# A change to a kernel

A Trainium2 kernel in raw Bass. Each change is traced through the code before it is run; then its result is given, and at the end why.

## The inputs

The reference program's inputs, by name, type and shape:

~~~text
L0_attn_x: float32 [4, 512, 128]
L0_attn_w_qkv: float32 [384, 128]
L0_attn_b_qkv: float32 [384]
L0_attn_w_out: float32 [128, 128]
L0_attn_b_out: float32 [128]
L0_ffn_Wg: float32 [128, 8]
L0_ffn_W1: float32 [8, 128, 256]
L0_ffn_b1: float32 [8, 256]
L0_ffn_W2: float32 [8, 256, 128]
L0_ffn_b2: float32 [8, 128]
L0_c: float32 [4, 128]
L0_wmod: float32 [128, 768]
L1_attn_Wq: float32 [128, 128]
L1_attn_Wk: float32 [128, 128]
L1_attn_Wv: float32 [128, 128]
L1_attn_Wo: float32 [128, 128]
L1_attn_bo: float32 [128]
L1_attn_betas: float32 [1, 4, 1, 1]
L1_attn_mem: float32 [4, 32, 32]
L1_attn_z: float32 [4, 32, 1]
L1_ffn_Wqkv: float32 [6, 128, 3072]
L1_ffn_q_scale: float32 [6, 64]
L1_ffn_k_scale: float32 [6, 64]
L1_ffn_Wo: float32 [6, 1024, 128]
L1_ffn_ln_g: float32 [6, 128]
L1_ffn_ln_b: float32 [6, 128]
L1_ffn_W1: float32 [6, 128, 682]
L1_ffn_b1: float32 [6, 682]
L1_ffn_W2: float32 [6, 341, 128]
L1_ffn_b2: float32 [6, 128]
L1_c: float32 [4, 128]
L1_wmod: float32 [128, 768]
~~~

## The kernel

This version passes the check below. Parts that the changes do not touch are left out, as marked.

~~~python
import math
from contextlib import ExitStack
import numpy as np
import concourse.bass as bass
from concourse import mybir
F32 = mybir.dt.float32
F32R = mybir.dt.float32r
BF16 = mybir.dt.bfloat16
ALU = mybir.AluOpType
ACT = mybir.ActivationFunctionType
AX = mybir.AxisListType
P = 128
B = 4
S = 512
T = S // P
EPS = 1e-5
BIG = -1e30
# ... lines 18 to 20 left out
DEPTH, HL, DL, WIN = 6, 16, 64, 32
INNER = HL * DL
PAIRS = HL // 2
DI = int(P * 4 * 2 / 3)
CH = [(0, P), (P, P), (2 * P, DI - 2 * P)]
FFC = len(CH)
GW = 32
G = P // GW
# ... lines 29 to 31 left out
def shape_constants():
# ... lines 33 to 36 left out
    alibi = np.where(d <= 0, d, BIG).astype(f)
    causal = np.where(d <= 0, 0.0, BIG).astype(f)
# ... lines 39 to 42 left out
    first = ok & ~((p[:, None] < WIN) & (j < WIN))
    wmask = np.stack([np.where(ok, 0.0, BIG), np.where(first, 0.0, BIG)], 1).astype(f)
    half = np.arange(0, DL, 2, dtype=f)
# ... lines 46 to 50 left out
    power = (t - S // 2) / f(WIN // 2)
# ... lines 52 to 63 left out
class Chain:
    def __init__(self, eng, sem, base=0):
        self.eng, self.sem, self.base, self.n = eng, sem, base, 0
# ... lines 67 to 69 left out
    def mark(self, ins):
        ins.then_inc(self.sem, 1)
        self.n += 1
    def settle(self):
        self.eng.wait_ge(self.sem, self.base + self.n)
DVE_A = 64
def build(nc, ins, out):
    ctx = ExitStack()
# ... lines 78 to 89 stand in the diff
        rot = sb("rot", [P, 4, T, DL])
        rev = sb("rev", [P, T, NE])
# ... lines 92 to 100 left out
        cw = sb("cw", [P, 3, 2, B])
        modT = sb("modT", [P, B, NMOD])
        gsgn = sb("gsgn", [P, B, NMOD])
        gneg = sb("gneg", [P, B, NMOD])
# ... lines 105 to 111 stand in the diff
        qks = sb("qks", [P, 2, DEPTH, DL])
        lcol = sb("lcol", [P, DEPTH, 9])
        lcur = sb("lcur", [P, 9])
        rtab = sb("rtab", [P, 4, T, DL])
# ... lines 116 to 128 stand in the diff
        Qm = nc.alloc_sbuf_tensor_at("Qm", [P, 2, S], F32R, offset=slab_at + 8 * G * S)
        ARENA = 27504
        arena = sb("arena", [P, ARENA])
        class Area:
            def __init__(self):
                self.at = 0
# ... lines 135 to 169 left out
        wmod = setup.take(2, 6 * P)
        rt = a.take(12, T * NE)
# ... lines 172 to 178 stand in the diff
        ss = a.take(2, 2 * HL).rearrange("p k (h u) -> p k h u", u=2)
        rr = a.take(2, HL)
        Vt = a.take(T, INNER)
        qT = a.take(PAIRS, P)
        kT = a.take(PAIRS, WIN + S)
# ... lines 184 to 191 left out
        fa = a.take(FFC, S)
        V2 = slab[:, 0:G * INNER].rearrange("p (b w f) -> p b w f", b=2, w=G)
        On = slab[:, G * INNER:(G + 1) * INNER]
        pj = ctx.enter_context(nc.psum_tensor("pj", [P, 2, S], F32))
        tr = ctx.enter_context(nc.psum_tensor("tr", [P, 2, S], F32))
        sc = ctx.enter_context(nc.psum_tensor("sc", [P, 2, S], F32))
        oo = ctx.enter_context(nc.psum_tensor("oo", [P, 2, S], F32))
# ... lines 199 to 204 left out
        ld_q, ld_k, ld_v, ld_wo, ld_ff = sem("ld_q"), sem("ld_k"), sem("ld_v"), sem("ld_wo"), sem("ld_ff")
        st_out = sem("st_out")
        dve_c, pool_c = sem("dve_c"), sem("pool_c")
        zeroed, passed = sem("zeroed"), sem("passed")
# ... lines 209 to 225 left out
        lg_mm, lg_sub, lg_exp, routed, s_tr, s_ev = (
            sem("lg_mm"), sem("lg_sub"), sem("lg_exp"), sem("routed"), sem("s_tr"), sem("s_ev"))
# ... lines 228 to 234 stand in the diff
            sem("qk_tr"), sem("qk_cp"), sem("sc_mm"), sem("t_sub"), sem("e_exp"), sem("ri_ok"))
        e_tr, on_ok, on_tr = sem("e_tr"), sem("on_ok"), sem("on_tr")
        v2_in = (sem("v2_even"), sem("v2_odd"))
        pt_cp, o_mm, o_cp, wo_mm, y_att, xs_f = (
            sem("pt_cp"), sem("o_mm"), sem("o_cp"), sem("wo_mm"), sem("y_att"), sem("xs_f"))
        w1_mm, gelu_ev, ff_ev, w2_mm, y_ff = (
            sem("w1_mm"), sem("gelu_ev"), sem("ff_ev"), sem("w2_mm"), sem("y_ff"))
        lnb_in, lnb_var, lnb_rstd, lnb_norm, lnb_back, lnb_out = (
            sem("lnb_in"), sem("lnb_var"), sem("lnb_rstd"), sem("lnb_norm"), sem("lnb_back"), sem("lnb_out"))
        wmask_ok = sem("wmask_ok")
        lc_ok = sem("lc_ok")
# ... lines 246 to 250 left out
        LNB = (lnb_in, lnb_var, lnb_rstd, lnb_norm, lnb_back, lnb_out, lnb_bn, lnb_ag)
        LNA_BANKS = [(tr[:, 0], tr[:, 1]) if i in (0, 7) else (sc[:, 1], oo[:, 1]) if i in (3, 4)
# ... lines 253 to 258 stand in the diff
                eng.wait_ge(s_, v_)
        def apart(eng):
            eng.sem_inc(passed, 1)
        block = ctx.enter_context(nc.Block())
        N_CONST = []
# ... lines 264 to 288 stand in the diff
                sp.dma_start(dst, src, allow_slow_non_contiguous=True).then_inc((ld_const, ld_late)[late], 16)
                N_CONST.append(late)
            load(ident[:, :], ins["ident"])
# ... lines 292 to 299 left out
            sp.wait_ge(zeroed, 1)
            for j in range(2):
                for c in range(3):
                    load(bst[c * GW:(c + 1) * GW, 0, j, :],
                         ins["L0_attn_b_qkv"][j * P:(j + 1) * P].rearrange("(g r) -> r g", g=G))
            load(bv[:, :], ins["L0_attn_b_qkv"][2 * P:3 * P].partition_broadcast(P))
# ... lines 306 to 312 stand in the diff
                sp.dma_start(xtok, x_v[bass.ds(b, 1)].rearrange("a p t k -> (a p) t k")).then_inc(ld_x, 16)
            load_x(0)
            load(wg[:, :], ins["L0_ffn_Wg"], 1)
            load(mw1, ins["L0_ffn_W1"].rearrange("e k h -> k e h"), 1)
            load(mw2, ins["L0_ffn_W2"].rearrange("e (c k) n -> k e c n", c=2), 1)
            for c in range(2):
                load(mb1[:, :, c], ins["L0_ffn_b1"][:, c * P:(c + 1) * P].rearrange("e k -> k e"), 1)
# ... lines 320 to 326 stand in the diff
                load(memz[h * D1:(h + 1) * D1, P + h:P + h + 1], ins["L1_attn_z"][h], 1)
            load(wmask[:, :, :], ins["wmask"], 1)
            load(rot[:, :, :, :], ins["rot"], 1)
# ... lines 330 to 333 left out
            for k, (o, n) in enumerate(CH):
                for part_ in range(2):
                    load(lcol[0:n, :, 3 + 3 * part_ + k],
                         ins["L1_ffn_b1"][:, part_ * DI + o:part_ * DI + o + n].rearrange("l k -> k l"), 1)
# ... lines 338 to 350 stand in the diff
                sp.dma_start(wo[:, :, :], w_v[bass.ds(l, 1)].rearrange("a k p n -> (a k) p n")
                             ).then_inc(ld_wo, 16)
            def ff_weights(l):
                wait(sp, w2_mm, l * B)
                apart(sp)
                sp.dma_start(w1[:, :], ins["L1_ffn_W1"][bass.ds(l, 1)].rearrange("a k n -> (a k) n")
                             ).then_inc(ld_ff, 16)
                for k, (o, n) in enumerate(CH):
                    sp.dma_start(w2[0:n, k, :],
                                 ins["L1_ffn_W2"][bass.ds(l, 1), o:o + n, :].rearrange("a k n -> (a k) n")
                                 ).then_inc(ld_ff, 16)
            def windows(g, t):
                sp.wait_ge(v_cp, g * 2 + 2)
                apart(sp)
                wait(sp, o_mm, g - 1)
                apart(sp)
                for u in range(2):
                    f = slice(u * S, (u + 1) * S)
                    for w in range(1, G):
                        sp.dma_start(V2[u * DL:(u + 1) * DL, t % 2, w, :],
                                     Vt[(w - 1) * WIN:(w + 1) * WIN, t, f]).then_inc(v2_in[t % 2], 16)
                    sp.dma_start(V2[u * DL + WIN:(u + 1) * DL, t % 2, 0, :], Vt[0:WIN, t, f]
                                 ).then_inc(v2_in[t % 2], 16)
                    if t > 0:
# ... lines 375 to 391 stand in the diff
            run_slots(sp, slot)
            out_v = out.rearrange("b (t p) k -> b p t k", p=P)
            with sp.Fori(0, B) as b:
                sp.wait_ge(f_cp, b + 1)
                sp.dma_start(out_v[bass.ds(b, 1)].rearrange("a p t k -> (a p) t k"), xn[:, :, :]
                             ).then_inc(st_out, 16)
            sp.wait_ge(st_out, 16 * B)
# ... lines 399 to 404 left out
        def _(pe):
            def mm(o, l, r, start=True, stop=True, **k):
                return nc.tensor.matmul(o, l, r, start=start, stop=stop, **k)
            def tp(o, i):
                return nc.tensor.transpose(o, i, ident[0:i.shape[0], 0:i.shape[0]])
            def norm_in(sems, bank, src):
                for t in range(T):
                    last = tp(bank[:, t * P:(t + 1) * P], src[:, t * P:(t + 1) * P])
                last.then_inc(sems[0], 1)
            def norm_back(sems, bank, k):
                pe.wait_ge(sems[3], k + 1)
                for t in range(T):
                    last = tp(bank[:, t * P:(t + 1) * P], xn[:, t, :])
                last.then_inc(sems[4], 1)
# ... lines 419 to 579 left out
            def project(g, t, c):
                if c < 2:
# ... lines 582 to 588 stand in the diff
                    pr = 4 * (j % 2) + u
                    last = tp(tr[:, j % 2, u * P:(u + 1) * P], ra[:, t % 2, j // 2, pr * P:(pr + 1) * P])
# ... lines 591 to 596 left out
            def turn_out(g, j):
                pe.wait_ge(on_ok, g + 1)
# ... lines 599 to 602 left out
            def window_scores(g, t, u):
                pe.wait_ge(qk_cp, g * 4 + 4)
                wait(pe, t_sub, g)
# ... lines 606 to 616 left out
            def values(n, g, t):
# ... lines 618 to 620 left out
                wait(pe, on_ok, g)
# ... lines 622 to 630 left out
            def ff_up(m, k):
                o, w = CH[k]
# ... lines 633 to 651 stand in the diff
                    for j in range(2):
                        if c_:
                            pe.wait_ge(qk_cp, g * 4 - 4 + j + 1)
                        else:
                            pe.wait_ge(o_cp, g * 2 - 6 + j + 1)
                        turn_probs(g - 2, j)
                def turn_q():
                    for j in range(2):
                        if isinstance(g, int) and g == 2:
                            pe.wait_ge(qk_cp, 2 + j + 1)
                        wait(pe, o_cp, g * 2 - 6 + j + 1)
                        turn(g - 1, t - 1, j)
                def turn_k():
                    for j in range(2):
                        if d_:
                            pe.wait_ge(pt_cp, g * 2 - 4 + j + 1)
                        else:
                            pe.wait_ge(qk_cp, g * 4 - 4 + j + 1)
                        turn(g - 1, t - 1, 2 + j)
                def out_():
                    for j in range(2):
                        if c_:
# ... lines 674 to 752 stand in the diff
            with pe.Fori(0, B) as b:
                pe.wait_ge(x_fin, b + 1)
# ... lines 755 to 759 left out
        def _(ve):
            v = nc.vector
            def ln_stats(sems, bank, k):
                ve.wait_ge(sems[0], k + 1)
                for t in range(T):
                    last = v.bn_stats(stats[:, t, :], bank[:, t * P:(t + 1) * P])
                last.then_inc(sems[6], 1)
                ve.wait_ge(sems[6], k + 1)
                apart(ve)
                for t in range(T):
                    last = v.bn_aggr(mv[:, t, :], stats[:, t, :])
                last.then_inc(sems[7], 1)
                ve.wait_ge(sems[7], k + 1)
                v.tensor_scalar(rstd[:, :], mv[:, :, 1], EPS, None, ALU.add).then_inc(sems[1], 1)
            def ln_apply(sems, bank, k):
                ve.wait_ge(sems[2], k + 1)
                for t in range(T):
                    last = v.tensor_scalar(xn[:, t, :], bank[:, t * P:(t + 1) * P], mv[:, t, 0:1],
                                           rstd[:, t:t + 1], ALU.subtract, ALU.mult)
                last.then_inc(sems[3], 1)
# ... lines 780 to 1012 left out
            def clamp(g, k):
                ve.wait_ge(ss_ok, g * 4 + 2 * k + 2)
                wait(ve, qk_rdy, g * 2 - 2 + k + 1)
                apart(ve)
                v.tensor_reduce(rr[:, k, :], ss[:, k, :, :], AX.X, ALU.max).then_inc(r_ok, 1)
            def soft1(g):
# ... lines 1019 to 1022 left out
                v.tensor_tensor(Tm.rearrange("p (a u) b -> p u a b", u=2),
                                sc[:, :, :].rearrange("p u (a b) -> p u a b", b=2 * WIN),
                                mx.rearrange("p (u a) -> p u a", u=2).unsqueeze(3)
                                .broadcast_to([P, 2, PAIRS, 2 * WIN]), ALU.subtract).then_inc(t_sub, 1)
            def soft2(g):
                ve.wait_ge(e_exp, g + 1)
                v.tensor_reduce(sm, Ex, AX.X, ALU.add).then_inc(sm_ok, 1)
                ve.wait_ge(sm_ok, g + 1)
                v.reciprocal(ri, sm).then_inc(ri_ok, 1)
            def weighted(g):
                ve.wait_ge(ri_ok, g + 1)
                wait(ve, on_tr, g * 2)
                ve.wait_ge(o_mm, g + 1)
                apart(ve)
                v.tensor_tensor(On.rearrange("p (a u d) -> p u a d", u=2, d=DL),
# ... lines 1038 to 1043 stand in the diff
                    v.tensor_tensor(rtab[:, 2 * k], rot[:, 2 * k], qv.broadcast_to([P, T, DL]), ALU.mult)
                    for u in range(2):
                        h_ = slice(u * DL // 2, (u + 1) * DL // 2)
                        o_ = slice((1 - u) * DL // 2, (2 - u) * DL // 2)
                        last = v.tensor_tensor(rtab[:, 2 * k + 1, :, h_], rot[:, 2 * k + 1, :, h_],
                                               qks[:, k, bass.ds(l, 1), o_].broadcast_to([P, T, DL // 2]),
                                               ALU.mult)
                last.then_inc(tabs, 1)
                ve.wait_ge(tabs, l + 1)
                apart(ve)
            def ff_gate(m, k):
                w = CH[k][1]
                ve.wait_ge(gelu_ev, m * FFC + k + 1)
# ... lines 1057 to 1115 stand in the diff
                ch = Chain(ve, dve_c, b * 2 + dve_setup + B // 2 * DVE_A)
                wait(ve, f_tr, b)
                ch.do(v.tensor_copy(mcur[:, 0:1, :], modT[:, bass.ds(b, 1), :]))
                ch.do(v.tensor_scalar(tmp[:, :], YT[:, bass.ds(b * S, S)], mcur[:, 0, 6 + GB:7 + GB], None,
                                      ALU.mult))
                v.tensor_tensor(xcur[:, 0, :], XT[:, bass.ds(b * S, S)], tmp[:, :], ALU.add).then_inc(x_fin, 1)
                ve.wait_ge(f_tr, b + 1)
                wait(ve, st_out, b * 16)
# ... lines 1124 to 1128 left out
        def _(ac):
            def act(o, i, f, **k):
                return nc.scalar.activation(o, i, f, **k)
# ... lines 1132 to 1134 left out
            def ln_finish(sems, bank, k, scale, bias, dst):
                ac.wait_ge(sems[4], k + 1)
                act(dst, bank, ACT.Identity, scale=scale, bias=bias).then_inc(sems[5], 1)
            def norm_end(p, i):
                c_, s_ = LN_COLS[i // 2]
# ... lines 1140 to 1148 left out
            def attention(p, k, u_):
# ... lines 1150 to 1193 left out
                act(oTs, tr[:, 0], ACT.Copy).then_inc(of_ev, 1)
# ... lines 1195 to 1208 left out
            with ac.Fori(0, B // 2) as p:
                ac.wait_ge(mod_cur, p + 1)
                norm_end(p, 0)
                for k in range(2):
                    attention(p, k, 0)
                    attention(p, k, 1)
                    if k == 0:
                        ac.wait_ge(ld_late, n_late)
                        experts(p, 0)
# ... lines 1218 to 1229 stand in the diff
            def copy_v(g, t, c):
                ac.wait_ge(pj_mm, g * 6 + c + 5)
                act(Vt[:, t, :].rearrange("p (u a d) -> p a u d", u=2, d=DL)[:, 4 * c:4 * c + 4],
                    pj[:, c].rearrange("p (a u d) -> p a u d", u=2, d=DL), ACT.Copy).then_inc(v_cp, 1)
            def take_qk_part(g, t, j):
# ... lines 1235 to 1238 left out
                act(dst, src, ACT.Copy).then_inc(qk_cp, 1)
            def take_probs(g, j):
                ac.wait_ge(e_tr, g * 2 + j + 1)
                if j == 0:
                    wait(ac, o_mm, g)
                act(PT[:, 4 * j:4 * j + 4, :], tr[:, j].rearrange("p (a b) -> p a b", b=P), ACT.Copy
                    ).then_inc(pt_cp, 1)
            def take_out(g, t, j):
                ac.wait_ge(on_tr, g * 2 + j + 1)
                act(oT[:, 4 * j:4 * j + 4, t * P:(t + 1) * P], tr[:, j].rearrange("p (a b) -> p a b", b=P),
                    ACT.Copy).then_inc(o_cp, 1)
            def gelu(m, k):
                w = CH[k][1]
# ... lines 1252 to 1263 stand in the diff
                    ac.wait_ge(t_sub, g)
                    wait(ac, e_tr, g * 2 - 2)
# ... lines 1266 to 1279 stand in the diff
                    square(g, 1)
# ... lines 1281 to 1328 stand in the diff
            p_ = nc.gpsimd
            ch = Chain(gp, pool_c)
            p_.memset(bst[:, :, :, :], 0.0).then_inc(zeroed, 1)
            p_.memset(memz[:, :], 0.0).then_inc(zeroed, 1)
            p_.memset(lcol[:, :, :], 0.0).then_inc(zeroed, 1)
            ch.do(p_.memset(half_neg[:, :], -0.5))
            gp.wait_ge(ld_const, n_const)
            def power(sems, k):
                gp.wait_ge(sems[1], k + 1)
                p_.tensor_tensor(rstd[:, :], rstd[:, :], half_neg[:, 0:T], ALU.pow).then_inc(sems[2], 1)
            def mask_heads(p, u_):
                b, hb, sbs, gb, ab, li = places(p, 0, u_)
                for h in range(H0):
# ... lines 1342 to 1344 left out
                    gp.wait_ge(st_lo, ab * 2 * G + 2 * g_ + 1)
                    if h >= 2:
                        gp.wait_ge(scores, (hb + h - 1) * T)
# ... lines 1348 to 1350 left out
            with gp.Fori(0, B // 2) as p:
                power(LNA, p * 8)
                mask_heads(p, 0)
                mask_heads(p, 1)
# ... lines 1355 to 1361 stand in the diff
                gp.wait_ge(rot_ev, g * 4 + 2 * k + 2)
                r_ = ra[:, t % 2, k, :]
                p_.tensor_tensor(r_, r_, rb[:, k, :], ALU.add).then_inc(sum_ok, 1)
                gp.wait_ge(r_ok, g * 2 + k + 1)
                p_.tensor_tensor(rr[:, k, :], rr[:, k, :], half_neg[:, 0:HL], ALU.pow).then_inc(pow_ok, 1)
                gp.wait_ge(sum_ok, g * 2 + k + 1)
                gp.wait_ge(pow_ok, g * 2 + k + 1)
# ... lines 1369 to 1382 stand in the diff
        'L1_attn_Wv', 'L1_attn_Wo', 'L1_attn_bo', 'L1_attn_betas', 'L1_attn_mem', 'L1_attn_z',
        'L1_ffn_Wqkv', 'L1_ffn_q_scale', 'L1_ffn_k_scale', 'L1_ffn_Wo', 'L1_ffn_ln_g', 'L1_ffn_ln_b',
# ... lines 1385 to 1398 left out
~~~

## The check

Each version is built for the chip and then run in the instruction-level simulator with its race detector on. The run must end, and the outputs must be finite and agree with the reference within bounds. A version can fail by a data race, a semaphore race, a deadlock, NaN or inf, wrong values, a read of memory that it has not written, or a refusal by the build. The simulator fills memory that was never written with NaN and refuses most reads of bytes that still belong to an earlier tile.

## Change 1, to the kernel above

~~~diff
--- before.py
+++ after.py
@@ -78,12 +78,15 @@
     with ctx:
         def sb(name, shape, dt=F32):
             return ctx.enter_context(nc.sbuf_tensor(name, shape, dt))
+        def here():
+            return (nc.sbuf_base + 31) // 32 * 32
         def sem(name):
             return ctx.enter_context(nc.semaphore(name))
         ident = sb("ident", [P, P])
         identb = sb("identb", [P, P], BF16)
-        alibi = sb("alibi", [P, S])
-        causal = sb("causal", [P, S])
+        biases_at = here()
+        biases = sb("biases", [P, 2, S])
+        alibi, causal = biases[:, 0, :], biases[:, 1, :]
         hm = sb("hm", [P, GW // D0])
         wmask = sb("wmask", [P, 2, 2 * WIN])
         wmaskb = sb("wmaskb", [P, 2, 2 * WIN], BF16)
@@ -105,7 +108,11 @@
         mcur = sb("mcur", [P, 2, NMOD])
         memz = sb("memz", [P, P + H1])
         beta = sb("beta", [P, 3, H1])
-        wqkv = sb("wqkv", [P, 3 * INNER])
+        wqkv_at = here()
+        wqkv = sb("wqkv", [P, 3, INNER])
+        w_lo = nc.alloc_sbuf_tensor_at("w_lo", [P, 3, INNER], F32R, offset=wqkv_at)
+        w_hi = (sb("wq_hi", [P, INNER], F32R), sb("wk_hi", [P, INNER], F32R),
+                nc.alloc_sbuf_tensor_at("wv_hi", [P, INNER], F32R, offset=biases_at))
         wo = sb("wo", [P, PAIRS, P])
         w1 = sb("w1", [P, 2 * DI])
         w2 = sb("w2", [P, FFC, P])
@@ -116,13 +123,17 @@
         XT = sb("XT", [P, B * S])
         YT = sb("YT", [P, B * S])
         xcur = sb("xcur", [P, 2, S])
+        hT_at = here()
         hT = sb("hT", [P, 2, S])
+        xs_lo = nc.alloc_sbuf_tensor_at("xs_lo", [P, S], F32R, offset=hT_at + 4 * S)
         xn = sb("xn", [P, T, P])
         stats = sb("stats", [P, T, 6])
         mv = sb("mv", [P, T, 2])
         rstd = sb("rstd", [P, T])
+        tmp_at = here()
         tmp = sb("tmp", [P, S])
-        slab_at = nc.sbuf_base
+        xs_hi = nc.alloc_sbuf_tensor_at("xs_hi", [P, S], F32R, offset=tmp_at)
+        slab_at = here()
         slab = sb("slab", [P, (2 * G + 2) * S])
         Qst = nc.alloc_sbuf_tensor_at("Qst", [P, G, S], F32R, offset=slab_at)
         Kst = nc.alloc_sbuf_tensor_at("Kst", [P, G, S], F32R, offset=slab_at + 4 * G * S)
@@ -172,7 +183,7 @@
         rs4 = a.take(6, T)
         sT = a.take(S)
         a = Area()
-        xsA, xsF, hB = tmp, xcur[:, 0, :], hT[:, 0, :]
+        xsF, hB = xcur[:, 0, :], hT[:, 0, :]
         ra = a.take(2, 2 * INNER).rearrange("p r (k n) -> p r k n", k=2)
         rb = a.take(2, INNER)
         sq = a.take(2, S)
@@ -228,7 +239,8 @@
         m_h, m_relu, m_bc, m_sc, m_y = (
             sem("m_h"), sem("m_relu"), sem("m_bc"), sem("m_sc"), sem("m_y"))
         y_in = sem("y_in")
-        xs_a, tabs = sem("xs_a"), sem("tabs")
+        xs_h, xs_m, xs_l, tabs = sem("xs_h"), sem("xs_m"), sem("xs_l"), sem("tabs")
+        wh_ok, wl_ok = (sem("wq_h"), sem("wk_h"), sem("wv_h")), (sem("wq_l"), sem("wk_l"), sem("wv_l"))
         pj_mm, sq_ev, rot_ev, ss_ok, qk_rdy, v_cp = (
             sem("pj_mm"), sem("sq_ev"), sem("rot_ev"), sem("ss_ok"), sem("qk_rdy"), sem("v_cp"))
         qk_tr, qk_cp, sc_mm, t_sub, e_exp, ri_ok = (
@@ -253,6 +265,7 @@
                      else (oo[:, 0], oo[:, 1]) for i in range(8)]
         LN_COLS = ((CA, SA), (CB, SB), (6 + CA, 6 + SA), (6 + CB, 6 + SB))
         FFB = (sc, tr, oo)
+        LD_W = (ld_q, ld_k, ld_v)
         LNB_BANKS = (oo[:, 0], oo[:, 1])
         def wait(eng, s_, v_):
             if not (isinstance(v_, int) and v_ <= 0):
@@ -264,25 +277,34 @@
         NB = DEPTH * B
         NTILE = NB * T
         class Slot:
-            def __init__(self, n, t, l, b, m, lm=None, ym=None, new=True, c_=True, d_=True):
-                self.args = (n, t, new, c_, d_, m, lm)
-                self.l, self.b, self.ym = l, b, ym
-                self.starts = new and t == 0 and isinstance(b, int)
-                self.later = new and isinstance(b, int) and not isinstance(l, int)
+            def __init__(self, l, b, t):
+                self.l, self.b, self.t = l, b, t
+                self.n = l * B + b
+                self.g = self.n * T + t
+                first, last = isinstance(l, int) and l == 0, isinstance(l, int) and l == DEPTH
+                self.later = not isinstance(l, int)
+                self.new = not last
+                self.c_ = t < 1 and b == 0 if last else not (first and b == 0 and t < 1)
+                self.d_ = t < 2 and b == 0 if last else not (first and b == 0 and t < 2)
+                self.m1 = None if (first and b < 1) or (last and b > 0) else self.n - 1
+                self.m2 = None if first and b < 2 else self.n - 2
+                self.l1 = l if b >= 1 else l - 1
+                self.l2 = l if b >= 2 else l - 1
+                self.y0, self.y1, self.y2 = ((b - k) % B * S for k in range(3))
+                self.ahead = None if last or (b == B - 1 and isinstance(l, int) and l == DEPTH - 1) else (b + 1) % B * S
         def run_slots(eng, slot):
+            tiles = [(b, t) for b in range(B) for t in range(T)]
+            for b, t in tiles[:-1]:
+                slot(Slot(0, b, t))
+            with eng.Fori(1, DEPTH) as l:
+                slot(Slot(l - 1, *tiles[-1]))
+                for b, t in tiles[:-1]:
+                    slot(Slot(l, b, t))
+            slot(Slot(DEPTH - 1, *tiles[-1]))
             for t in range(T):
-                slot(Slot(0, t, 0, 0, m=None, c_=t >= 1, d_=t >= 2))
-            with eng.Fori(1, B) as b:
-                for t in range(T):
-                    slot(Slot(b, t, 0, b, m=b - 1, lm=0, ym=b - 1))
-            with eng.Fori(1, DEPTH) as l:
-                for t in range(T):
-                    slot(Slot(l * B, t, l, 0, m=l * B - 1, lm=l - 1, ym=B - 1))
-                with eng.Fori(1, B) as b:
-                    for t in range(T):
-                        slot(Slot(l * B + b, t, l, b, m=l * B + b - 1, lm=l, ym=b - 1))
-            for t in range(T):
-                slot(Slot(NB, t, DEPTH, 0, m=NB - 1, lm=DEPTH - 1, ym=B - 1, new=False, c_=t < 1, d_=t < 2))
+                slot(Slot(DEPTH, 0, t))
+            for t in range(2):
+                slot(Slot(DEPTH, 1, t))
         @block.sync
         def _(sp):
             def load(dst, src, late=0):
@@ -306,7 +328,7 @@
             load(bout[:, 0:1], ins["L0_attn_b_out"].unsqueeze(1))
             load(bout[:, 1:2], ins["L1_attn_bo"].unsqueeze(1))
             load(hm[:, :], ins["hm"])
-            load(alibi[:, :], ins["alibi"])
+            load(alibi, ins["alibi"])
             x_v = ins["L0_attn_x"].rearrange("b (t p) k -> b p t k", p=P)
             def load_x(b):
                 sp.wait_ge(x_tr, b + 1)
@@ -320,7 +342,7 @@
             load(mb2[:, :], ins["L0_ffn_b2"], 1)
             load(rev[:, :, :], ins["rev"], 1)
             load_x(1)
-            load(causal[:, :], ins["causal"], 1)
+            load(causal, ins["causal"], 1)
             sp.wait_ge(zeroed, 3)
             for h in range(H1):
                 load(memz[h * D1:(h + 1) * D1, h * D1:(h + 1) * D1], ins["L1_attn_mem"][h], 1)
@@ -338,13 +360,12 @@
             with sp.Fori(2, B) as b:
                 load_x(b)
             w_v = ins["L1_ffn_Wo"].rearrange("l (p k) n -> l k p n", k=P)
-            def qkv_weights(l):
-                for k, s_ in enumerate((ld_q, ld_k, ld_v)):
-                    wait(sp, pj_mm, l * (6 * T * B) - 4 + 2 * k if not (isinstance(l, int) and l == 0) else 0)
-                    apart(sp)
-                    sp.dma_start(wqkv[:, k * INNER:(k + 1) * INNER],
-                                 ins["L1_ffn_Wqkv"][bass.ds(l, 1), :, k * INNER:(k + 1) * INNER]
-                                 .rearrange("a k n -> (a k) n")).then_inc(s_, 16)
+            def qkv_weights(l, k):
+                wait(sp, pj_mm, (l * (T * B) - 1) * 6 + 2 + 2 * k)
+                apart(sp)
+                sp.dma_start(wqkv[:, k, :],
+                             ins["L1_ffn_Wqkv"][bass.ds(l, 1), :, k * INNER:(k + 1) * INNER]
+                             .rearrange("a k n -> (a k) n")).then_inc(LD_W[k], 16)
             def wo_weights(l):
                 wait(sp, wo_mm, l * (2 * B))
                 apart(sp)
@@ -375,17 +396,21 @@
                         sp.dma_start(V2[u * DL:u * DL + WIN, t % 2, 0, :], Vt[P - WIN:P, t - 1, f]
                                      ).then_inc(v2_in[t % 2], 16)
             def slot(s_):
-                n, t, new, c_, d_, m, lm = s_.args
-                g = n * T + t
-                if s_.later and t == 0:
-                    qkv_weights(s_.l)
-                if c_:
+                l, b, t, g = s_.l, s_.b, s_.t, s_.g
+                if s_.later and b == 0 and t == 0:
+                    qkv_weights(l, 2)
+                if s_.c_:
                     windows(g - 1, (t - 1) % T)
-                if s_.later and t == 2:
-                    wo_weights(s_.l)
-                if s_.later and t == 3:
-                    ff_weights(s_.l)
-            qkv_weights(0)
+                if s_.later and b == 0 and t == 2:
+                    wo_weights(l)
+                if s_.later and b == 1 and t == 1:
+                    ff_weights(l)
+                if s_.ahead is not None and b == B - 1 and t == T - 1:
+                    qkv_weights(l + 1, 0)
+                    qkv_weights(l + 1, 1)
+            for k in range(3):
+                sp.dma_start(wqkv[:, k, :], ins["L1_ffn_Wqkv"][0, :, k * INNER:(k + 1) * INNER]
+                             ).then_inc(LD_W[k], 16)
             wo_weights(0)
             ff_weights(0)
             sp.wait_ge(zeroed, 7)
@@ -582,7 +607,11 @@
                     wait(pe, v_cp, g * 2 - 1 + c)
                 else:
                     pe.wait_ge(rot_ev, g * 4 + c - 1)
-                mm(pj[:, c % 2], xsA[:, t * P:(t + 1) * P], wqkv[:, c * S:(c + 1) * S]).then_inc(pj_mm, 1)
+                x_, w_ = slice(t * P, (t + 1) * P), slice(c % 2 * S, (c % 2 + 1) * S)
+                k = c // 2
+                mm(pj[:, c % 2], xs_hi[:, x_], w_hi[k][:, w_], stop=False)
+                mm(pj[:, c % 2], xs_hi[:, x_], w_lo[:, k, w_], start=False, stop=False)
+                mm(pj[:, c % 2], xs_lo[:, x_], w_hi[k][:, w_], start=False).then_inc(pj_mm, 1)
             def turn(g, t, j):
                 pe.wait_ge(qk_rdy, g * 2 + j // 2 + 1)
                 for u in range(4):
@@ -633,19 +662,19 @@
                 mm(FFB[k][0:w, 0], w1[:, DI + o:DI + o + w], hB)
                 mm(FFB[k][0:w, 1], w1[:, o:o + w], hB).then_inc(w1_mm, 1)
             def slot(s_):
-                n, t, new, c_, d_, m, lm = s_.args
-                g = n * T + t
+                l, b, t, n, g = s_.l, s_.b, s_.t, s_.n, s_.g
+                new, c_, d_, m1, m2 = s_.new, s_.c_, s_.d_, s_.m1, s_.m2
                 n2, t2 = (n, t - 2) if t >= 2 else (n - 1, t + 2)
-                ff = m is not None
+                tiles = g - 2 if new or b == 0 and t < 3 else NTILE
                 def values_():
-                    if ff and t == 0:
-                        pe.wait_ge(y_ff, m + 1)
-                    if ff and t == 1:
-                        pe.wait_ge(y_att, m * 2 + 1)
-                    if ff and t == 2:
-                        pe.wait_ge(y_att, m * 2 + 2)
-                    if ff and t == 3:
-                        pe.wait_ge(lnb_out, m + 1)
+                    if t == 0 and m1 is not None:
+                        pe.wait_ge(y_att, m1 * 2 + 1)
+                    if t == 1 and m2 is not None:
+                        pe.wait_ge(y_ff, m2 + 1)
+                    if t == 2 and m1 is not None:
+                        pe.wait_ge(y_att, m1 * 2 + 2)
+                    if t == 3 and m1 is not None:
+                        pe.wait_ge(lnb_out, m1 + 1)
                     values(n2, g - 2, t2)
                 def turn_probs_():
                     pe.wait_ge(e_exp, g - 1)
@@ -674,79 +703,82 @@
                             pe.wait_ge(qk_cp, g * 4 - 4 + 2 + j + 1)
                         else:
                             pe.wait_ge(pt_cp, g * 2 - 4 + j + 1)
-                        if ff and t == 3:
-                            pe.wait_ge(ff_ev, m * FFC + 2)
+                        if t == 0 and m2 is not None:
+                            pe.wait_ge(ff_ev, m2 * FFC + 2)
                         turn_out(g - 2, j)
-                def wo_half(i):
+                def wo_half(m, i):
                     pe.wait_ge(o_cp, (m * T + 2 + 2 * i) * 2)
-                    pe.wait_ge(on_ok, g - 2)
-                    if i == 0:
-                        pe.wait_ge(ld_wo, lm * 16 + 16)
                     half = slice(i * (S // 2), (i + 1) * (S // 2))
                     for p_ in range(PAIRS):
                         last = mm(oo[:, 0, half], wo[:, p_, :], oT[:, p_, half], start=(p_ == 0),
                                   stop=(p_ == PAIRS - 1))
                     last.then_inc(wo_mm, 1)
                 if new:
-                    if s_.starts:
-                        pe.wait_ge(ld_q, s_.l * 16 + 16)
+                    if b == 0 and t == 0:
+                        pe.wait_ge(wl_ok[0], l + 1)
                     if t < 2:
-                        pe.wait_ge(xs_a, n * 2 + t + 1)
+                        pe.wait_ge(xs_l, n * 2 + t + 1)
                     project(g, t, 0)
                     project(g, t, 1)
                 if c_:
                     turn_q()
-                if ff and 1 <= t <= 2:
-                    wo_half(t - 1)
-                if ff and t == 3:
-                    norm_back(LNB, LNB_BANKS[1], m)
+                if t == 0 and m2 is not None:
+                    pe.wait_ge(t_sub, g - 1 if c_ else NTILE)
+                    if b == 2:
+                        pe.wait_ge(ld_ff, s_.l2 * 64 + 64)
+                    ff_up(m2, 0)
+                if t == 1 and m2 is not None:
+                    for k, (o, w) in enumerate(CH):
+                        pe.wait_ge(ff_ev, m2 * FFC + 3)
+                        last = mm(oo[:, 0], w2[0:w, k, :], fa[0:w, k, :], start=(k == 0), stop=(k == FFC - 1))
+                    last.then_inc(w2_mm, 1)
+                if t == 2 and m1 is not None:
+                    pe.wait_ge(on_ok, g - 2)
+                    wo_half(m1, 1)
                 if new:
-                    if s_.starts:
-                        pe.wait_ge(ld_k, s_.l * 16 + 16)
+                    if b == 0 and t == 0:
+                        pe.wait_ge(wl_ok[1], l + 1)
                     project(g, t, 2)
                 if d_:
                     turn_probs_()
-                if ff and t == 3:
-                    pe.wait_ge(lnb_out, m + 1)
-                    pe.wait_ge(t_sub, g - 1 if new else NTILE)
-                    pe.wait_ge(ld_ff, lm * 64 + 64)
-                    ff_up(m, 0)
+                if t == 3 and m1 is not None:
+                    norm_back(LNB, LNB_BANKS[1], m1)
                 if c_:
                     turn_k()
+                if new:
+                    project(g, t, 3)
                 if d_:
                     values_()
-                if new:
-                    project(g, t, 3)
+                if t == 0 and m2 is not None:
+                    if c_:
+                        pe.wait_ge(qk_cp, g * 4)
+                    ff_up(m2, 1)
                 if c_:
-                    if ff and t == 3:
-                        pe.wait_ge(ff_ev, m * FFC + 1)
+                    if t == 0 and m2 is not None:
+                        pe.wait_ge(ff_ev, m2 * FFC + 1)
                     window_scores(g - 1, (t - 1) % T, 0)
                 if new:
-                    if s_.starts:
-                        pe.wait_ge(ld_v, s_.l * 16 + 16)
+                    if b == 0 and t == 0:
+                        pe.wait_ge(wl_ok[2], l + 1)
                     project(g, t, 4)
-                if ff and t == 3:
-                    pe.wait_ge(qk_cp, g * 4 if new else NTILE * 4)
-                    pe.wait_ge(o_cp, g * 2 - 4 if new else NTILE * 2)
-                    ff_up(m, 1)
                 if c_:
                     window_scores(g - 1, (t - 1) % T, 1)
+                if t == 0 and m2 is not None:
+                    pe.wait_ge(on_ok, g - 1 if d_ else NTILE)
+                    ff_up(m2, 2)
+                if d_:
+                    out_()
+                if t == 2 and m1 is not None:
+                    pe.wait_ge(xs_f, m1 + 1)
+                    pe.wait_ge(on_ok, g - 1 if d_ else NTILE)
+                    norm_in(LNB, LNB_BANKS[0], xsF)
                 if new:
                     project(g, t, 5)
-                if ff and t == 3:
-                    pe.wait_ge(on_ok, g - 1 if d_ else NTILE)
-                    ff_up(m, 2)
-                if d_:
-                    out_()
-                if ff and t == 2:
-                    pe.wait_ge(xs_f, m + 1)
-                    pe.wait_ge(on_ok, g - 1 if d_ else NTILE)
-                    norm_in(LNB, LNB_BANKS[0], xsF)
-                if ff and t == 3:
-                    for k, (o, w) in enumerate(CH):
-                        pe.wait_ge(ff_ev, m * FFC + 3)
-                        last = mm(oo[:, 0], w2[0:w, k, :], fa[0:w, k, :], start=(k == 0), stop=(k == FFC - 1))
-                    last.then_inc(w2_mm, 1)
+                if new and t == 3:
+                    if b == 0:
+                        pe.wait_ge(ld_wo, l * 16 + 16)
+                    pe.wait_ge(on_ok, g - 1)
+                    wo_half(n, 0)
             pe.wait_ge(wmask_ok, 1)
             run_slots(pe, slot)
             pe.wait_ge(y_ff, NB + 1)
@@ -1038,6 +1070,9 @@
                                 oo[:, :, :].rearrange("p u (a d) -> p u a d", d=DL),
                                 ri.rearrange("p (a u) -> p u a", u=2).unsqueeze(3)
                                 .broadcast_to([P, 2, PAIRS, DL]), ALU.mult).then_inc(on_ok, 1)
+            def weights_low(l, k):
+                ve.wait_ge(wh_ok[k], l + 1)
+                v.tensor_tensor(w_lo[:, k, :], wqkv[:, k, :], w_hi[k][:, :], ALU.subtract).then_inc(wl_ok[k], 1)
             def tables(l):
                 for k in range(2):
                     qv = qks[:, k, bass.ds(l, 1), :]
@@ -1057,59 +1092,64 @@
                 v.scalar_tensor_tensor(out=fa[0:w, k, :], in0=FFB[k][0:w, 1], scalar=lcur[0:w, 3 + k:4 + k],
                                        in1=ge[0:w, k, :], op0=ALU.add, op1=ALU.mult).then_inc(ff_ev, 1)
             def slot(s_):
-                n, t, new, c_, d_, m, lm = s_.args
-                g = n * T + t
-                ff = m is not None
-                y = YT[:, bass.ds(s_.ym * S, S)] if ff else None
+                l, b, t, n, g = s_.l, s_.b, s_.t, s_.n, s_.g
+                new, c_, d_, m1, m2 = s_.new, s_.c_, s_.d_, s_.m1, s_.m2
                 def add_attention(i):
-                    half = YT[:, bass.ds(s_.ym * S + i * (S // 2), S // 2)]
-                    ve.wait_ge(wo_mm, m * 2 + i + 1)
+                    half = YT[:, s_.y1 + i * (S // 2):s_.y1 + (i + 1) * (S // 2)]
+                    ve.wait_ge(wo_mm, m1 * 2 + i + 1)
                     apart(ve)
                     v.tensor_tensor(half, oo[:, 0, i * (S // 2):(i + 1) * (S // 2)], half, ALU.add
                                     ).then_inc(y_att, 1)
-                if s_.starts:
-                    tables(s_.l)
-                if ff and t == 3:
-                    ln_apply(LNB, LNB_BANKS[0], m)
+                if new and b == 0 and t == 0:
+                    tables(l)
                 if new:
                     wait(ve, qk_tr, g * 4 - 8 + 2)
                     rotate(g, t, 0)
                     lengths(g, 0)
-                if d_:
-                    soft2(g - 2)
+                if t == 3 and m1 is not None:
+                    ln_apply(LNB, LNB_BANKS[0], m1)
                 if new:
                     rotate(g, t, 1)
                     lengths(g, 1)
                     clamp(g, 0)
-                if ff and 1 <= t <= 2:
-                    add_attention(t - 1)
-                if ff and t == 3:
-                    ve.wait_ge(lc_ok, m + 1)
-                    ff_gate(m, 0)
+                if t == 0 and m1 is not None:
+                    add_attention(0)
+                if t == 1 and m2 is not None:
+                    y = YT[:, s_.y2:s_.y2 + S]
+                    ve.wait_ge(w2_mm, m2 + 1)
+                    apart(ve)
+                    v.scalar_tensor_tensor(out=y, in0=oo[:, 0], scalar=lcur[:, 2:3], in1=y,
+                                           op0=ALU.add, op1=ALU.add).then_inc(y_ff, 1)
+                if t == 2 and m1 is not None:
+                    add_attention(1)
+                if d_:
+                    soft2(g - 2)
+                if t == 0 and m2 is not None:
+                    ff_gate(m2, 0)
                 if new:
                     wait(ve, qk_tr, g * 4 - 8 + 4)
                     rotate(g, t, 2)
                     lengths(g, 2)
+                if d_:
+                    weighted(g - 2)
+                if new:
                     rotate(g, t, 3)
                     lengths(g, 3)
                     clamp(g, 1)
-                if d_:
-                    weighted(g - 2)
-                if ff and t == 3:
-                    ff_gate(m, 1)
+                if t == 0 and m2 is not None:
+                    ff_gate(m2, 1)
                 if c_:
                     soft1(g - 1)
-                if ff and t == 2:
-                    ln_stats(LNB, LNB_BANKS[0], m)
-                if ff and t == 3:
-                    ff_gate(m, 2)
-                    ve.wait_ge(w2_mm, m + 1)
-                    apart(ve)
-                    v.scalar_tensor_tensor(out=y, in0=oo[:, 0], scalar=lcur[:, 2:3], in1=y,
-                                           op0=ALU.add, op1=ALU.add).then_inc(y_ff, 1)
+                if t == 0 and m2 is not None:
+                    ff_gate(m2, 2)
+                if t == 2 and m1 is not None:
+                    ln_stats(LNB, LNB_BANKS[0], m1)
+                if s_.ahead is not None and b == B - 1 and t == T - 1:
+                    weights_low(l + 1, 1)
             v.tensor_copy(wmaskb[:, :, :], wmask[:, :, :]).then_inc(wmask_ok, 1)
             ve.sem_inc(y_ff, 1)
-            ve.wait_ge(zeroed, 8)
+            ve.wait_ge(zeroed, 9)
+            weights_low(0, 1)
             run_slots(ve, slot)
             ve.wait_ge(y_ff, NB + 1)
             def finish(b):
@@ -1218,12 +1258,16 @@
                         experts(p, 1)
                 norm_end(p, 7)
             hp = P // 2
-            ac.wait_ge(zeroed, 8)
+            ac.wait_ge(zeroed, 9)
             ac.wait_ge(y_in, B + 1)
             def shifted(dst, y, lo, hi):
                 act(dst[0:hp, lo:hi], y[0:hp, lo:hi], ACT.Copy)
                 a_ = max(lo, 1)
                 return act(dst[hp:P, a_:hi], y[hp:P, a_ - 1:hi - 1], ACT.Copy)
+            def weights_high(l, k):
+                ac.wait_ge(LD_W[k], l * 16 + 16)
+                apart(ac)
+                act(w_hi[k][:, :], wqkv[:, k, :], ACT.Copy).then_inc(wh_ok[k], 1)
             def square(g, c):
                 ac.wait_ge(pj_mm, g * 6 + c + 1)
                 act(sq[:, c % 2], pj[:, c % 2], ACT.Square).then_inc(sq_ev, 1)
@@ -1252,12 +1296,14 @@
                 ac.wait_ge(w1_mm, m * FFC + k + 1)
                 act(ge[0:w, k, :], FFB[k][0:w, 0], ACT.Gelu, bias=lcur[0:w, 6 + k:7 + k]).then_inc(gelu_ev, 1)
             def slot(s_):
-                n, t, new, c_, d_, m, lm = s_.args
-                g, g2, t2 = n * T + t, n * T + t - 2, (t - 2) % T
-                ff = m is not None
+                l, b, t, n, g = s_.l, s_.b, s_.t, s_.n, s_.g
+                new, c_, d_, m1, m2 = s_.new, s_.c_, s_.d_, s_.m1, s_.m2
+                g2, t2 = g - 2, (t - 2) % T
                 def out_():
                     if t == 2:
-                        wait(ac, wo_mm, n * 2)
+                        wait(ac, wo_mm, n * 2 - 1)
+                    if t == 0:
+                        wait(ac, wo_mm, n * 2 - 2)
                     for j in range(2):
                         take_out(g2, t2, j)
                 def exp_():
@@ -1266,14 +1312,7 @@
                     wait(ac, sm_ok, g - 1)
                     apart(ac)
                     act(Ex, Tm, ACT.Exp, scale=8.0).then_inc(e_exp, 1)
-                y0 = YT[:, bass.ds(s_.b * S, S)] if new and t == 0 else None
                 if new:
-                    if t == 0:
-                        if not (isinstance(s_.l, int) and s_.l == 0):
-                            ac.wait_ge(y_ff, n - B + 2)
-                        wait(ac, pj_mm, n * (6 * T) - 18)
-                        apart(ac)
-                        shifted(xsA, y0, 0, P).then_inc(xs_a, 1)
                     wait(ac, ss_ok, g * 4 - 1)
                     square(g, 0)
                     wait(ac, ss_ok, g * 4)
@@ -1281,48 +1320,62 @@
                 if c_:
                     take_qk_part(g - 1, (t - 1) % T, 0)
                     take_qk_part(g - 1, (t - 1) % T, 1)
-                if ff and t == 3:
-                    ac.wait_ge(lc_ok, m + 1)
-                    ln_finish(LNB, LNB_BANKS[1], m, lcur[:, 0:1], lcur[:, 1:2], hB)
+                if new and t == 0:
+                    wait(ac, pj_mm, n * (6 * T))
+                    apart(ac)
+                    shifted(xs_hi, YT[:, s_.y0:s_.y0 + S], P, S).then_inc(xs_h, 1)
+                if t == 0 and m2 is not None:
+                    gelu(m2, 0)
                 if new:
-                    if t == 0:
-                        wait(ac, pj_mm, n * (6 * T))
-                        apart(ac)
-                        shifted(xsA, y0, P, S).then_inc(xs_a, 1)
                     ac.wait_ge(ss_ok, g * 4 + 1)
                     square(g, 2)
                 if d_:
                     take_probs(g2, 0)
                     take_probs(g2, 1)
-                if ff and t == 3:
-                    gelu(m, 0)
+                if t == 3 and m1 is not None:
+                    ac.wait_ge(lc_ok, m1 + 1)
+                    ln_finish(LNB, LNB_BANKS[1], m1, lcur[:, 0:1], lcur[:, 1:2], hB)
                 if c_:
                     take_qk_part(g - 1, (t - 1) % T, 2)
                     take_qk_part(g - 1, (t - 1) % T, 3)
                 if new:
                     ac.wait_ge(ss_ok, g * 4 + 2)
                     square(g, 3)
-                if ff and t == 2:
-                    y = YT[:, bass.ds(s_.ym * S, S)]
-                    ac.wait_ge(y_att, m * 2 + 2)
+                if t == 0 and m2 is not None:
+                    gelu(m2, 1)
+                if t == 2 and m1 is not None:
+                    ac.wait_ge(y_att, m1 * 2 + 2)
                     apart(ac)
-                    shifted(xsF, y, 0, S).then_inc(xs_f, 1)
-                    ac.wait_ge(y_ff, m + 1)
+                    shifted(xsF, YT[:, s_.y1:s_.y1 + S], 0, S).then_inc(xs_f, 1)
+                    wait(ac, y_ff, n)
                     apart(ac)
-                    act(lcur[:, :].unsqueeze(1), lcol[:, bass.ds(lm, 1), :], ACT.Copy).then_inc(lc_ok, 1)
+                    act(lcur[:, :].unsqueeze(1), lcol[:, bass.ds(s_.l1, 1), :], ACT.Copy).then_inc(lc_ok, 1)
+                if s_.ahead is not None and t == 3:
+                    if b == B - 1:
+                        weights_high(l + 1, 0)
+                    if not (isinstance(l, int) and l == 0 and b < B - 1):
+                        ac.wait_ge(y_ff, n + 1 - B + 2)
+                    ac.wait_ge(pj_mm, n * (6 * T) + 6)
+                    apart(ac)
+                    shifted(xs_hi, YT[:, s_.ahead:s_.ahead + S], 0, P).then_inc(xs_h, 1)
                 if new:
                     wait(ac, o_mm, g - T + 2)
+                    if b == 0 and t == 0:
+                        weights_high(l, 2)
                     copy_v(g, t, 0)
-                if ff and t == 3:
-                    gelu(m, 1)
+                if t == 0 and m2 is not None:
+                    gelu(m2, 2)
+                if s_.ahead is not None and b == B - 1 and t == 3:
+                    weights_high(l + 1, 1)
+                if d_:
+                    out_()
                 if new:
                     copy_v(g, t, 1)
-                if ff and t == 3:
-                    gelu(m, 2)
-                if d_:
-                    out_()
                 if c_:
                     exp_()
+            weights_high(0, 0)
+            shifted(xs_hi, YT[:, 0:S], 0, P).then_inc(xs_h, 1)
+            weights_high(0, 1)
             run_slots(ac, slot)
         @block.gpsimd
         def _(gp):
@@ -1355,7 +1408,7 @@
                 for i in range(3, 8):
                     power(LNA, p * 8 + i)
             gp.wait_ge(y_in, B + 1)
-            for area in (kT[:, :, 0:WIN], V2, xsA[:, 0:1], xsF[:, 0:1]):
+            for area in (kT[:, :, 0:WIN], V2, xs_hi[:, 0:1].bitcast(F32), xs_lo[:, 0:1].bitcast(F32), xsF[:, 0:1]):
                 p_.memset(area, 0.0).then_inc(zeroed, 1)
             p_.memset(ss[:, :, :, 1], 1e-24).then_inc(zeroed, 1)
             def normed(g, t, k):
@@ -1369,14 +1422,42 @@
                 r3 = r_.rearrange("p (h d) -> p h d", d=DL)
                 p_.tensor_tensor(r3, r3, rr[:, k, :].unsqueeze(2).broadcast_to([P, HL, DL]), ALU.mult
                                  ).then_inc(qk_rdy, 1)
+            def low_half(k, y, lo, hi):
+                gp.wait_ge(xs_h, k)
+                apart(gp)
+                hp = P // 2
+                p_.tensor_tensor(xs_lo[0:hp, lo:hi], y[0:hp, lo:hi], xs_hi[0:hp, lo:hi], ALU.subtract
+                                 ).then_inc(xs_m, 1)
+                gp.wait_ge(xs_m, k)
+                a_ = max(lo, 1)
+                p_.tensor_tensor(xs_lo[hp:P, a_:hi], y[hp:P, a_ - 1:hi - 1], xs_hi[hp:P, a_:hi], ALU.subtract
+                                 ).then_inc(xs_l, 1)
+                gp.wait_ge(xs_l, k)
+                apart(gp)
+            def weights_low(l, k):
+                gp.wait_ge(wh_ok[k], l + 1)
+                p_.tensor_tensor(w_lo[:, k, :], wqkv[:, k, :], w_hi[k][:, :], ALU.subtract).then_inc(wl_ok[k], 1)
             def slot(s_):
-                n, t, new, c_, d_, m, lm = s_.args
-                g = n * T + t
-                if m is not None and t == 3:
-                    power(LNB, m)
-                if new:
+                l, b, t, n, g = s_.l, s_.b, s_.t, s_.n, s_.g
+                if t == 3 and s_.m1 is not None:
+                    power(LNB, s_.m1)
+                if s_.new:
+                    if t == 0:
+                        wait(gp, qk_rdy, g * 2)
+                        low_half(n * 2 + 2, YT[:, s_.y0:s_.y0 + S], P, S)
                     normed(g, t, 0)
+                    if b == 0 and t == 0:
+                        weights_low(l, 2)
+                    if s_.ahead is not None and t == 3:
+                        gp.wait_ge(qk_rdy, g * 2 + 1)
+                        if b == B - 1:
+                            weights_low(l + 1, 0)
+                            gp.wait_ge(wl_ok[0], l + 2)
+                        low_half(n * 2 + 3, YT[:, s_.ahead:s_.ahead + S], 0, P)
                     normed(g, t, 1)
+            weights_low(0, 0)
+            gp.wait_ge(wl_ok[0], 1)
+            low_half(1, YT[:, 0:S], 0, P)
             run_slots(gp, slot)
 _INS = ['L0_attn_x', 'L0_attn_w_qkv', 'L0_attn_b_qkv', 'L0_attn_w_out', 'L0_attn_b_out', 'L0_ffn_Wg',
         'L0_ffn_W1', 'L0_ffn_b1', 'L0_ffn_W2', 'L0_ffn_b2', 'L0_c', 'L0_wmod', 'L1_attn_Wq', 'L1_attn_Wk',
~~~

### Trace

1. The diff, hunk by hunk.
 - Allocation: `biases` holds alibi and causal. `w_lo` overlays wqkv, `wv_hi` overlays biases, `xs_lo` overlays hT[:,1], `xs_hi` overlays tmp. wq_hi and wk_hi are new (8192 bytes).
 - Semaphores: xs_h, xs_m, xs_l, wh_ok[3], wl_ok[3] replace xs_a.
 - Slot/run_slots: all 16 tiles of a layer unrolled and the last tile rotated. m1 = n-1, m2 = n-2. The tail is Slot(6,0,0..3), Slot(6,1,0..1).
 - SP: qkv loads split by k, ff_weights moved to b=1,t=1.
 - PE: three F32R matmuls per projection; wo half 0 at t=3; LNB at t=2 and 3; ff_up at the next batch's t=0; w2 at t=1. The explicit `pe.wait_ge(lnb_out, m + 1)` before ff_up goes away.
 - DVE, ACT, Pool: stages reordered; weights_high, weights_low and low_half added; zeroed count 9.

2. zeroed: three early memsets, five areas, then ss: 3+5+1 = 9. ACT and DVE wait for 9. SP's 7 covers V2, which is increment 5. Closed.

3. xs counters. The initial shift gives xs_h = 1; slot (n,0) gives 2n+2; `ahead` at (n,3) gives 2n+3. low_half waits on and increments the same numbers. PE waits `xs_l, n * 2 + t + 1`: for n=0, 1 then 2; for n=5, 11 then 12. Overwriting columns P:S waits for pj_mm 24n, and columns 0:P for 24n+6. Both follow the last PE read. Column 0 of the upper half of xs_hi and xs_lo comes from the memsets. Closed.

4. Weights. Is w_lo overwritten early by the DMA? `(l * (T * B) - 1) * 6 + 2 + 2 * k` for l=1 gives 92, 94, 96; tile 15 ends chunk pairs at 15·6+2, +4, +6, the same values. w_hi is written after LD_W, so after those reads. The in-place subtraction waits for wh_ok, and PE waits for wl_ok[k] at l+1 on each layer's first tile. At (3,3) SP loads k=0 and 1 after projections that need neither new weight set, so no cycle appears. Closed. F32R outputs with F32 inputs on Pool: the Trainium skill does not say anything against them. The accumulation group is start on the first, stop on the last, one bank, 512 columns: legal.

5. Output projection. wo_half(n,0) at (n,3) yields wo_mm 2n+1; wo_half(n,1) at (n+1,2) yields 2n+2. add_attention waits for these values. take_out at t=2 waits for 2n-1, at t=0 for 2n-2, matching the half of oT each overwrites. wo_weights(1) waits for 8, reached at slot (1,0,2), before ld_wo is needed at t=3. Closed.

6. FF weights and y. w2_mm for m2 comes at (n,1). ff_weights(l) waits for lB, reached at n=lB+1, t=1; PE asks for ld_ff at b=2. For l=1: w2_mm 4, ld_ff 128. Closed. The ahead shift waits for y_ff n-1, meaning m=n-3 finished (initial 1 plus n-2). Closed.

7. lcur. ACT rewrites it at t=2 after y_ff n, so m2 is finished. DVE lost its lc_ok wait, but gelu_ev follows ACT's own lc_ok wait before ln_finish. Closed.

8. PSUM banks in a middle batch. ff_up 0 (sc) waits for t_sub g-1; window_scores waits for ff_ev m2·3+1. ff_up 1 (tr) waits for qk_cp 4g, and turn_out for ff_ev +2. ff_up 2 (oo) waits for on_ok g-1; w2 waits for ff_ev +3. values_ waits for y_att or y_ff at t = 0, 1, 2. These close for middle slots.

9. hB: which wait makes ff_up see the finished LayerNorm? ACT writes it at t=3 by `ln_finish(LNB, LNB_BANKS[1], m1, lcur[:, 0:1], lcur[:, 1:2], hB)`, incrementing lnb_out. PE reads it in `mm(FFB[k][0:w, 0], w1[:, DI + o:DI + o + w], hB)`. The printed ff_up body has no wait. The PE's only remaining lnb_out wait is inside values_: `if t == 3 and m1 is not None: pe.wait_ge(lnb_out, m1 + 1)`. values_ runs only under `if d_:`.
 Middle batch, n=5, t=3: d_ is true, lnb_out 5 is waited on, and slot (6,0) reads hB for m2=4. Ordered.

10. The same at the tail. Slot(6,0,3): last is true, so `self.d_ = t < 2 and b == 0` gives False. m1 = 23. PE does `norm_back(LNB, LNB_BANKS[1], m1)`, which waits only for lnb_norm 24 (sems[3]) and increments lnb_back. values_ is skipped, so no wait for lnb_out 24 is issued. new is False, so neither a projection nor a wo_half follows.
 Slot(6,1,0): m2 = 26-... n = 25, so m2 = 23 and m1 is None. c_ and d_ are False. PE executes `pe.wait_ge(t_sub, NTILE)`, met since slot (6,0,0). `b == 2` is false, so there is no ld_ff wait. Then ff_up(23, 0) reads hB.

11. Could another wait order it? PE waits after norm_back: t_sub 96, an old value. ACT's ln_finish can start only after lnb_back, which norm_back's final transpose itself raises. So PE goes from those transposes straight to the hB matmuls, while ACT is only then released to write hB. Nothing PE waits on comes after ln_finish. The Trainium skill ("The Big Picture") says engines run in parallel and synchronize only through semaphores. The read and the write of hT[:,0] are unordered on every schedule. PE most likely also reads batch 22's stale hB, which is finite.

12. Neighbours: ff_up(23,1) waits for nothing with c_ False, but tr was drained by o_cp 192 in wo_half(23,1). ff_up(23,2) waits for on_ok NTILE only, while ACT may still be reading oo[:,1] in ln_finish; `gelu` on ACT cannot come before that, yet PE is not held by it. A second bank hazard from the same missing wait.

13. Could an earlier failure come first? Space cannot be totalled because allocations are hidden; the growth is 8192 bytes and wv_hi reuses biases. Alibi and causal readers are hidden but sit before y_in as far as printed. No cycle was found in the slot order. The forecast is a data race: in the drain, PE reads hB for batch 23 with no wait on lnb_out, because that wait lives in a branch that d_ turns off. Wrong values would be the secondary symptom of the same hole.

Verdict before the run: it fails with a data race (chance of passing: 4 in 100).

### Result

The version failed with a data race.

~~~text
PsumBankConflict: PSUM bank conflict (core 0): PE WRITE(oo) and the earlier DVE READ(oo) both use PSUM bank 6, partitions 0-31, and nothing orders them: the earlier instruction is DVE instruction #1660 and engine PE is only synchronized with DVE instructions through #1657.
Prior Instruction I-14146 : DVE TensorScalarPtr out=[dt.float32@YT_set:[[2048, 128], [1, 512]]] in=[dt.float32@oo_set:[[1024, 128], [1, 512]], dt.float32@lcur_set+2:[[9, 128], [1, 1]], dt.float32@YT_set:[[2048, 128], [1, 512]]] op0=AluOpType.add reverse0=False op1=AluOpType.add reverse1=False apply_transpose=False is_tensor_scalar_addr=False is_scalar_tensor_tensor=True is_tensor_tensor_scan=False negate_second_output=False  update:S[y_ff]++1
Current Instruction I-5259 :  PE Matmult out=[dt.float32@oo_set:[[1024, 32], [1, 64]]] in=[dt.float32@slab_set+2048:[[5120, 64], [1, 64]], dt.float32@arena_set+18832:[[27504, 64], [1, 32]]] start_tensor_calc=True stop_tensor_calc=True tile_size=(64, 32) tile_position=(0, 0) 
~~~

## Trying a fix

The message pairs DVE #1660, which reads `oo` and raises `y_ff`, with the PE value matmul I-5259; PE is synchronized only through #1657. `ve.sem_inc(y_ff, 1)` makes `y_ff` m2+2 after batch m2. The change moved `w2` into the slot whose `values_` then waits at t == 1 for `pe.wait_ge(y_ff, m2 + 1)`: the batch before. For n=2, m2=0, that is 1, met by the initial increment. The old t == 0 wait counted correctly. PE must wait for m2+2, at that line. The other printed `y_ff` waits, `n`, `n + 1 - B + 2` and `NB + 1`, count correctly. Another missing wait, named in steps 10 and 11, stands in the tail: `ff_up(23, 0)` reads `hB` without `lnb_out` 24. A wait for m2+1 before `ff_up(m2, 0)` supplies it, and also frees `oo[:, 1]` for `ff_up(23, 2)`.

~~~diff
--- before.py
+++ after.py
@@ -671,5 +671,5 @@
                         pe.wait_ge(y_att, m1 * 2 + 1)
                     if t == 1 and m2 is not None:
-                        pe.wait_ge(y_ff, m2 + 1)
+                        pe.wait_ge(y_ff, m2 + 2)
                     if t == 2 and m1 is not None:
                         pe.wait_ge(y_att, m1 * 2 + 2)
@@ -727,4 +727,5 @@
                     if b == 2:
                         pe.wait_ge(ld_ff, s_.l2 * 64 + 64)
+                    pe.wait_ge(lnb_out, m2 + 1)
                     ff_up(m2, 0)
                 if t == 1 and m2 is not None:
~~~

With `y_ff` at m2+2, the value matmuls follow the DVE read of `oo`. DVE reaches that read after `clamp(g, 0)`, which needs nothing from these matmuls, so no cycle appears. `lnb_out` m2+1 is raised one slot before its new wait, also in the tail. Neither edit takes space. The run stopped early, so a hidden fault in later slots, the weight overlays or the numeric bounds remains the main risk. Chance of passing: 80 in 100.

The patched version passed the check.

The run confirms the two waits together; neither hunk was tested alone, and the patched version was not run on a chip. The patch cures the reported fault. `pe.wait_ge(y_ff, m2 + 2)` holds all of this slot's value matmuls until the DVE read is done, also those into `oo[:, 1]`, which that read does not touch. The `lnb_out` wait adds order only in the drain, since `values_` at t = 3 already supplies it elsewhere. It could also stand in the drain after `norm_back`.

## Why change 1 failed

A wait must count the semaphore's start value and the event it guards. The old `m + 1` at t = 0 covered the preceding slot's add, and `project(g, t, 2)` likely waited for a later DVE rotation too. After the move, `project(g, t, 3)` waits only for a rotation before the add. On a chip, the Trainium skill's PSUM page says, a TensorE write and a VectorE read of one bank and quadrant at once raise `PSUM_COLLISION` and mostly return wrong data.

The trace in hindsight. The forecast had the kind of failure right, a data race, but the place wrong: steps 9 to 11 decided on hB in the drain, while the message names a conflict on oo that the y_ff wait lets through. Step 8 is false: "These close for middle slots". At t = 1 the wait is m2 + 1 = n - 1, which covers only m up to n - 3. Steps 6 and 7 had counted the initial 1. Step 13 is false in naming the drain race as the one met. The lnb_out gap of steps 9 to 12 holds by the printed code. The patched version closes it with `pe.wait_ge(lnb_out, m2 + 1)`; no run reported that race.

To carry over. When a pipeline stage moves to another slot, recount every wait on its semaphore from the semaphore's initial increment, and check which batch's increment the wait must cover after the move.
